# A change to a kernel

A Trainium2 kernel in raw Bass. Each change is traced through the code before it is run; then its result is given, and at the end why.

## The inputs

From the reference program:

~~~python
kernel_name = 'mk_adj_ffn_d1_adj_256_5d840a'
~~~

The reference program's inputs, by name, type and shape:

~~~text
x: float32 [4096, 256]
adj: int32 [4096, 4096]
L0_gnn_W: float32 [4, 256, 64]
L0_gnn_a: float32 [4, 128, 1]
L0_ffn_ln1_w: float32 [256]
L0_ffn_ln2_w: float32 [256]
L0_ffn_wq: float32 [256, 256]
L0_ffn_wk: float32 [128, 256]
L0_ffn_wv: float32 [128, 256]
L0_ffn_wo: float32 [256, 256]
L0_ffn_router_w: float32 [8, 256]
L0_ffn_w1: float32 [8, 682, 256]
L0_ffn_w2: float32 [8, 256, 682]
L0_ffn_w3: float32 [8, 682, 256]
~~~

## The kernel

This version passes the check below. Parts that the changes do not touch are left out, as marked.

~~~python
from contextlib import ExitStack
import numpy as np
import concourse.bass as bass
from concourse import mybir
P = 128
N = 4096
C = 256
KC = C // P
NT = N // P
CH = 512
NC = N // CH
TPC = CH // P
H = 4
D = C // H
DA = D + 1
PARTS = 3
GW = PARTS * DA
KV = 2
# ... lines 19 to 22 left out
MF = HID // P
MR = HID - MF * P
# ... lines 25 to 27 left out
TOK = 256
# ... lines 29 to 52 left out
    def sb(self, name, shape, dt=F32):
        return self.ctx.enter_context(self.nc.sbuf_tensor(name, shape, dt))
    def bank(self, name, dt=F32, banks=1):
        cols = banks * (512 if dt == F32 else 1024)
        return self.ctx.enter_context(self.nc.psum_tensor(name, [P, cols], dt))
    def sem(self, name):
        if not self.sems:
            self.ctx.callback(self.clear)
        self.sems.append(self.nc.alloc_semaphore(name=name))
        return self.sems[-1]
# ... lines 63 to 67 left out
        self.eng, self.sem, self.n = eng, sem, 0
# ... lines 69 to 72 left out
def spread(ap, axis, count):
    ap = ap.unsqueeze(axis)
    shape = list(ap.shape)
    shape[axis] = count
    return ap.to_broadcast(shape)
# ... lines 78 to 83 left out
    last = chain.eng.tensor_tensor(y, y, t, ALU.mult)
# ... lines 85 to 88 left out
def graph_prepare(nc, io, keep):
# ... lines 90 to 92 left out
    BW = TPC * H * DA
    GROUPS = ((0, 1), (1, 3), (3, 5), (5, 7), (7, 8))
    GROUP_AFTER = {0: 1, 2: 2, 4: 3, 6: 4}
    with ExitStack() as ctx:
# ... lines 97 to 99 left out
        val = space[:].rearrange("p (b n d) -> p b n d", b=3, d=DA)
# ... lines 101 to 107 left out
        ident = m.sb("gp_ident", [P, P])
# ... lines 109 to 117 left out
        wh = m.sb("gp_wh", [P, NT, H, DA])
# ... lines 119 to 159 left out
        def _(sp):
# ... lines 161 to 167 left out
            sp.dma_start(ident[:], io["ident"]).then_inc(loaded, 16)
# ... lines 169 to 177 left out
        def _(pool):
            pool.memset(wh[:, :, :, D:DA], 1.0).then_inc(set_up, 1)
# ... lines 180 to 186 left out
        def _(pe):
# ... lines 188 to 195 left out
            def turn(unit):
# ... lines 197 to 199 left out
                for it in range(TPC):
                    for k in range(KC):
                        last = pe.transpose(ps_t[k][:, it * P:(it + 1) * P], xn[:, it, k * P:(k + 1) * P], ident[:])
# ... lines 203 to 221 left out
            pe.transpose(ps_r[:, 0:P], s1c.rearrange("p h t -> p (h t)"), ident[:]).then_inc(s1_turned, 1)
# ... lines 223 to 228 left out
        def _(act):
# ... lines 230 to 233 left out
            def keep_turned(unit):
# ... lines 235 to 237 left out
                for k in range(KC):
                    act.activation(xt[unit % 2][:, k, :], ps_t[k][:], ACT.Copy).then_inc(xt_kept, 1)
            def keep_rows(unit):
                for pair in range(2):
# ... lines 242 to 244 left out
                    act.activation(wh[:, of, :, 0:D], got[:, :, 0:C].rearrange("p b (h d) -> p b h d", h=H), ACT.Copy).then_inc(wh_kept, 1)
                    act.activation(keep.s[:, of, :, :], got[:, :, C:C + 2 * H].rearrange("p b (s h) -> p b s h", s=2), ACT.Copy).then_inc(s_kept, 1)
# ... lines 247 to 258 left out
            def part(i):
                n, e = i // 2, i % 2
                return (keep.ge, keep.gf)[e][:, n * TPC * H:(n + 1) * TPC * H, :]
            for i in range(BLOCKS + 1):
                if i < BLOCKS:
                    act.wait_ge(val_done, i + 1)
                    act.activation(part(i)[:, :, 0:DA], val[:, i % 3], ACT.Copy).then_inc(hi_done, 1)
                if i == 0:
# ... lines 267 to 270 left out
                    act.activation(rows, ps_r[:, 0:P], ACT.Copy).then_inc(rows_kept, 1)
                else:
                    act.wait_ge(rest_done, i)
                    act.activation(part(i - 1)[:, :, DA:2 * DA], val[:, (i - 1) % 3], ACT.Copy).then_inc(mid_done, 1)
        @block.vector
        def _(dve):
# ... lines 277 to 311 left out
            dve.tensor_tensor(d2, s2, spread(ca[:], 1, NT), ALU.subtract).then_inc(exps_in, 1)
            chain.step(dve.tensor_tensor(u, s1, spread(ca[:], 1, NT), ALU.add))
# ... lines 314 to 316 left out
            def part(i):
# ... lines 318 to 320 left out
            for i in range(BLOCKS + 2):
                if i < BLOCKS:
# ... lines 323 to 328 left out
                    dve.tensor_tensor(val[:, i % 3], wh[:, tiles, :, :].rearrange("p t h d -> p (t h) d"),
                                      spread((e2, f2)[e][:, tiles, :].rearrange("p t h -> p (t h)"), 2, DA), ALU.mult).then_inc(val_done, 1)
                if 1 <= i <= BLOCKS:
                    dve.wait_ge(hi_done, i)
                    dve.tensor_tensor(val[:, (i - 1) % 3], val[:, (i - 1) % 3], part(i - 1)[:, :, 0:DA], ALU.subtract).then_inc(rest_done, 1)
                if i >= 2:
                    dve.wait_ge(mid_done, i - 1)
                    dve.tensor_tensor(part(i - 2)[:, :, 2 * DA:3 * DA], val[:, (i - 2) % 3], part(i - 2)[:, :, DA:2 * DA], ALU.subtract).then_inc(lo_done, 1)
# ... lines 337 to 350 left out
def graph_attention(nc, io, keep):
# ... lines 352 to 366 left out
    with ExitStack() as ctx:
# ... lines 368 to 374 left out
        te = m.sb("ga_te", [P, TPC, 2, DA])
        lone = m.sb("ga_lone", [P, TPC, 1])
        den = m.sb("ga_den", [P, TPC, 1])
        acc = [m.bank(f"ga_acc{b}", F32, TPC) for b in range(2)]
# ... lines 379 to 392 left out
        def _(pool):
# ... lines 394 to 400 left out
        def _(sp):
# ... lines 402 to 419 left out
        def _(pe):
            with pe.Fori(0, NC) as c:
                for h in range(H):
                    pe.wait_ge(acc_free, c * H + (h + 1))
                    for n in range(QH):
                        for r, (mask, ready, used, g) in enumerate(((pos, pos_done, pos_used, keep.ge), (neg, neg_done, neg_used, keep.gf))):
                            pe.wait_ge(ready, c * (H * QH) + (h * QH + n + 1))
                            for j in range(QUAD):
                                jt = QUAD * n + j
                                for it in range(TPC):
                                    last = pe.matmul(acc[h % 2][:, it * 512 + r * GW:it * 512 + (r + 1) * GW],
                                                     mask[:, n % MASKS, j, it * P:(it + 1) * P], g[:, jt * H + h, :],
                                                     start=jt == 0 and r == 0, stop=jt == NT - 1, skip_group_check=True)
                            last.then_inc(used, 1)
        @block.scalar
        def _(act):
# ... lines 436 to 453 left out
        def _(dve):
            def tail(g, k):
                c, h = g // H, g % H
                parts = acc[h % 2][:].rearrange("p (i c) -> p i c", i=TPC)
# ... lines 458 to 466 left out
                elif k == 2:
                    dve.wait_ge(steps, before + 1)
                    dve.wait_ge(acc_free, g + 3)
                    ins = dve.tensor_tensor(te[:], te[:], spread(keep.ef[:, c * TPC:(c + 1) * TPC, h, :], 3, DA), ALU.mult)
                elif k < 7:
# ... lines 472 to 474 left out
                    elif k == 4:
                        ins = dve.tensor_scalar(lone[:], te[:, :, 0, D:DA], 0.0, None, ALU.is_equal)
                    elif k == 5:
                        ins = dve.tensor_tensor(den[:], te[:, :, 0, D:DA], lone[:], ALU.add)
# ... lines 479 to 518 left out
            def tails_at(g, n, half):
                if g > 0:
                    for k in TAIL_AT.get((n, half), ()):
                        tail(g - 1, k)
# ... lines 523 to 533 left out
            for k in range(7 + 2 * TPC):
                tail(HEADS - 1, k)
def products(pe, out, lhs, rhs, start=True, stop=True, shared=False):
    n = len(lhs)
    for k in range(n):
        (lh, ll), (rh, rl) = lhs[k], rhs[k]
        pe.matmul(out, lh, rh, start=start and k == 0, stop=False, skip_group_check=shared)
        pe.matmul(out, lh, rl, start=False, stop=False, skip_group_check=shared)
        last = pe.matmul(out, ll, rh, start=False, stop=stop and k == n - 1, skip_group_check=shared)
    return last
def project_qkv(nc, io, keep):
    with ExitStack() as ctx:
        m = Pool(nc, ctx)
        y = keep.y
        va, ident = keep.va, keep.ident
# ... lines 549 to 582 left out
        y_done = m.sem("pq_y_done")
# ... lines 584 to 612 left out
        def moved_before(c):
            return 16 * sum(moves(k) for k in range(c % 2, c, 2))
        @block.sync
        def _(sp):
            def load_trig(c, b):
                sp.dma_start(trig[b][:], io["trig"][:, :, bass.ds(c * CH, CH)]).then_inc(trig_in[b], 16)
            def chunk(c, b, last):
# ... lines 620 to 624 left out
                high, low = rh[b], rl[b]
                for j in range(3):
                    sp.wait_ge(rh_done, c * 3 + (j + 1))
                    sp.wait_ge(rl_done, c * 3 + (j + 1))
                    if j == 0 and c < EARLY:
                        for w in range(2):
# ... lines 631 to 633 left out
                            sp.dma_start(keep.qb[n][0:D, :].bitcast(F32), low[head, 0, :].bitcast(F32)).then_inc(moved[b], 16)
                    elif j < 2:
                        sp.dma_start(io["q_high"][j * P:(j + 1) * P, at], high[:, j, :].bitcast(F32)).then_inc(moved[b], 16)
                        sp.dma_start(io["q_low"][j * P:(j + 1) * P, at], low[:, j, :].bitcast(F32)).then_inc(moved[b], 16)
                    else:
                        sp.dma_start(keep.ks0[0:D, at].bitcast(F32), high[0:D, 2, :].bitcast(F32)).then_inc(moved[b], 16)
                        sp.dma_start(keep.ks0[D:P, at].bitcast(F32), low[0:D, 2, :].bitcast(F32)).then_inc(moved[b], 16)
                        sp.dma_start(keep.kb0[0:D, at].bitcast(F32), high[0:D, 2, :].bitcast(F32)).then_inc(moved[b], 16)
                        sp.dma_start(io["k_high"][D:P, at], high[D:P, 2, :].bitcast(F32)).then_inc(moved[b], 16)
                        sp.dma_start(io["k_low"][D:P, at], low[D:P, 2, :].bitcast(F32)).then_inc(moved[b], 16)
            for q in range(len(PIECES_X)):
                of = slice(*PIECES_X[q])
                sp.dma_start(y[:, of, :], io["out"][0:N, :].rearrange("(t p) f -> p t f", p=P)[:, of, :]).then_inc(x1_in[q], 16)
                if q == 0:
                    sp.dma_start(raw, io["w_qkv"].rearrange("(k p) o -> p k o", p=P)).then_inc(loaded, 16)
                    sp.dma_start(ln1[:], io["ln1"]).then_inc(loaded, 16)
                    sp.dma_start(ident[:], io["ident"]).then_inc(loaded, 16)
# ... lines 651 to 655 left out
        def _(pool):
            pool.memset(va[:, :, :, D:DA].bitcast(F32), 1.0).then_inc(ones_set, 1)
            pool.memset(va[:, :, :, DA + D:VW].bitcast(F32), 0.0).then_inc(ones_set, 1)
            pool.wait_ge(ones_set, 2)
            pool.memset(keep.kb0[D:DA, :].bitcast(F32), 1.0).then_inc(ones_set, 1)
            for tile, name in ((keep.identb, "ident"), (keep.late_k, "late_k"), (keep.late_q, "late_q")):
# ... lines 662 to 665 left out
        def _(act):
            def high_part(c, b):
                act.wait_ge(turned, c + 1)
                for k in range(KC):
                    act.activation(hh[b][:, k, :], ps_t[k][:], ACT.Copy, scale=ln1[:, k:k + 1]).then_inc(hh_done, 1)
            def normalise(c):
                for it in range(TPC):
                    t = bass.ds(c * TPC + it, 1)
                    act.activation(y[:, t, :], y[:, t, :], ACT.Identity, scale=rstd[:, t], bias=shift[:, t]).then_inc(y_done, 1)
                for it in range(TPC):
                    t = bass.ds(c * TPC + it, 1)
                    act.wait_ge(y_done, c * TPC + (it + 1))
                    act.activation(hn[:, it:it + 1, :], y[:, t, :], ACT.Copy, scale=rstd2[:, t]).then_inc(hn_done, 1)
# ... lines 679 to 685 left out
            def chunk(c, b, last):
# ... lines 687 to 690 left out
                for j in range(3):
# ... lines 692 to 695 left out
                    act.activation(rh[b][:, j, :], ta[:, j, :], ACT.Copy).then_inc(rh_done, 1)
                act.wait_ge(v_done, c + 1)
                act.activation(va[:, bass.ds(c * TPC, TPC), :, 0:D].rearrange("p t g d -> p (t g) d"),
                               ps_v[:].rearrange("p (t g d) -> p (t g) d", g=KV, d=D), ACT.Copy).then_inc(vh_done, 1)
            act.wait_ge(loaded, 16 * LOADS)
            act.activation(wh[:], raw, ACT.Copy).then_inc(wh_done, 1)
# ... lines 702 to 707 left out
        def _(pe):
            def turn(c):
                pe.wait_ge(hn_done, c * TPC + TPC)
                for k in range(KC):
                    for it in range(TPC):
                        last = pe.transpose(ps_t[k][:, it * P:(it + 1) * P], hn[:, it, k * P:(k + 1) * P], ident[:])
# ... lines 714 to 740 left out
        def _(dve):
# ... lines 742 to 747 left out
            def chunk(c, b, last):
# ... lines 749 to 757 left out
                    dve.wait_ge(tb_done, c * 3 + (j + 1))
                    dve.wait_ge(ta_done, c * 3 + (j + 1))
                    dve.tensor_tensor(ta[:, j, :], ta[:, j, :], tb[:, j, :], ALU.add).then_inc(rope_done, 1)
                    dve.wait_ge(rope_done, c * 3 + (j + 1))
                    dve.wait_ge(rh_done, c * 3 + (j + 1))
                    dve.tensor_tensor(rl[b][:, j, :], ta[:, j, :], rh[b][:, j, :].bitcast(F32), ALU.subtract).then_inc(rl_done, 1)
                dve.wait_ge(vh_done, c + 1)
                vt = va[:, bass.ds(c * TPC, TPC), :, :].rearrange("p t g d -> p (t g) d")
                dve.tensor_tensor(vt[:, :, DA:DA + D], ps_v[:].rearrange("p (t g d) -> p (t g) d", g=KV, d=D),
                                  vt[:, :, 0:D].bitcast(F32), ALU.subtract).then_inc(vl_done, 1)
            def stats(t):
                for q in range(len(PIECES_X)):
                    if t == PIECES_X[q][0]:
                        dve.wait_ge(x1_in[q], 16)
                dve.bn_stats(st[:, t, :], y[:, t, :]).then_inc(stats_done, 1)
            def scales(g):
                of = slice(*GROUPS[g])
                dve.wait_ge(stats_done, of.stop)
                layer_norm_tail(chain, st[:, of, :], mu[:, of], var[:, of], tmp[:, of], var_done, mean_square[:, of])
                inverse_root(chain, var[:, of], root[:, of], rstd[:, of], tmp[:, of], root_done, g + 1)
                chain.step(dve.scalar_tensor_tensor(shift[:, of], mu[:, of], -1.0, rstd[:, of], ALU.mult, ALU.mult))
                chain.step(dve.tensor_tensor(mean_square[:, of], mean_square[:, of], rstd[:, of], ALU.mult))
                chain.step(dve.tensor_tensor(mean_square[:, of], mean_square[:, of], rstd[:, of], ALU.mult))
                dve.tensor_scalar(mean_square[:, of], mean_square[:, of], 1e-6, None, ALU.add).then_inc(ms_done, 1)
                inverse_root(chain, mean_square[:, of], root[:, of], rstd2[:, of], tmp[:, of], root2_done, g + 1, scales_done)
            for t in range(GROUPS[0][1]):
                stats(t)
            scales(0)
            dve.wait_ge(loaded, 16 * LOADS)
            dve.wait_ge(wh_done, 1)
            dve.tensor_tensor(wl[:], raw, wh[:].bitcast(F32), ALU.subtract).then_inc(wl_done, 1)
            for t in range(GROUPS[0][1], NT // 2):
                stats(t)
            low_part(0, 0)
            for t in range(NT // 2, NT):
                stats(t)
            scales(1)
            run(dve, chunk)
def sequence_attention(nc, io, keep):
    QB = 6
    SCORES_AHEAD = 2
    SPREAD_AHEAD = 5
# ... lines 800 to 805 stand in the diff
    ROUNDS = [(0, c, b) for c in range(NC) for b in range(2)] + [(1, c, b) for c in reversed(range(NC)) for b in range(2)]
    R = len(ROUNDS)
    first = [(n, it, kc, CH if kc < c else (it + 1) * P) for n, (_, c, _) in enumerate(ROUNDS) for it in range(TPC) for kc in range(c + 1)]
    second = [(n, kt, max(0, kt - c * TPC) * P) for n, (_, c, _) in enumerate(ROUNDS) for kt in range((c + 1) * TPC)]
    T = len(second)
    begin = [next(t for t in range(T) if second[t][0] == n) for n in range(R)] + [T]
    spread_at = {max(0, begin[n] - SPREAD_AHEAD): n for n in range(1, R)}
    def first_plan():
        due = [max(0, begin[n] - MAXIMA_AHEAD) if n != 2 else begin[n] - SPREAD_AHEAD - 1 for n in range(R)]
        now, left, plan = begin[2], 0.0, []
        for t in range(T):
            left += max([(begin[n + 1] - now) / (due[n] - t + 1) for n in range(2, R) if begin[n + 1] > now] or [0])
            some = min(int(left + 1e-6), T - now)
            left -= some
            plan.append(range(now, now + some))
            now += some
        return plan
# ... lines 823 to 828 stand in the diff
        ones = m.sb("sa_ones", [P, DA], F32R)
        zeros = m.sb("sa_zeros", [P, RW])
        ks = [keep.ks0, m.sb("sa_ks1", [P, N], F32R)]
        kb = [keep.kb0, m.sb("sa_kb1", [DA, N], F32R)]
        va = [keep.va[:, :, g, :] for g in range(KV)]
        EARLY = len(keep.qa)
        qa = keep.qa + [m.sb(f"sa_qa{b}", [P, CH], F32R) for b in range(EARLY, QB)]
        qb = keep.qb + [m.sb(f"sa_qb{b}", [DA, CH], F32R) for b in range(EARLY, QB)]
# ... lines 837 to 845 stand in the diff
        ps_s = [m.bank(f"sa_ps_s{b}") for b in range(3)]
        ps_y = m.bank("sa_ps_y")
        ps_m = m.bank("sa_ps_m")
        ps_x = m.bank("sa_ps_x")
        ones_set = m.sem("sa_ones_set")
        zeros_set = m.sem("sa_zeros_set")
        blanked = m.sem("sa_blanked")
        k_in = [m.sem(f"sa_k_in{w}") for w in range(len(PIECES_KV))]
        kb_set = m.sem("sa_kb_set")
        q_in = [m.sem(f"sa_q_in{b}") for b in range(QB)]
        scored = [m.sem(f"sa_scored{b}") for b in range(2)]
        part_max = [m.sem(f"sa_part_max{b}") for b in range(2)]
        max_done = m.sem("sa_max_done")
        diag_done = m.sem("sa_diag_done")
        spread_done = m.sem("sa_spread_done")
        shift_done = m.sem("sa_shift_done")
        full_scored = m.sem("sa_full_scored")
        exp_done = m.sem("sa_exp_done")
# ... lines 864 to 871 stand in the diff
        block = ctx.enter_context(nc.Block())
        @block.sync
        def _(sp):
            def load_k(w):
                at = slice(PIECES_KV[w][0] * CH, PIECES_KV[w][1] * CH)
                sp.dma_start(ks[1][0:D, at].bitcast(F32), io["k_high"][D:P, at]).then_inc(k_in[w], 16)
                sp.dma_start(ks[1][D:P, at].bitcast(F32), io["k_low"][D:P, at]).then_inc(k_in[w], 16)
                sp.dma_start(kb[1][0:D, at].bitcast(F32), io["k_high"][D:P, at]).then_inc(k_in[w], 16)
            def load_q(n):
                g, c, b = ROUNDS[n]
                head, at = slice((2 * g + b) * D, (2 * g + b + 1) * D), slice(c * CH, (c + 1) * CH)
                sp.dma_start(qa[n % QB][0:D, :].bitcast(F32), io["q_high"][head, at]).then_inc(q_in[n % QB], 16)
                sp.dma_start(qa[n % QB][D:P, :].bitcast(F32), io["q_high"][head, at]).then_inc(q_in[n % QB], 16)
                sp.dma_start(qb[n % QB][0:D, :].bitcast(F32), io["q_low"][head, at]).then_inc(q_in[n % QB], 16)
            for n in range(EARLY, QB):
                load_q(n)
            for n, (g, c, b) in enumerate(ROUNDS):
                if n == 4:
                    for w in range(len(PIECES_KV)):
                        load_k(w)
                sp.wait_ge(y_done, n + 1)
                col = (2 * g + b) * D
                sp.dma_start(io["ya"][c * CH:(c + 1) * CH, col:col + D].rearrange("(t p) d -> p t d", p=P), yo[n % 2][:]).then_inc(stored[n % 2], 16)
                if n + QB < R:
                    sp.wait_ge(p_used, begin[n + 1])
                    load_q(n + QB)
                if n in BLANKED_AT:
                    if n == BLANKED_AT.start:
                        sp.wait_ge(zeros_set, 1)
                    at = (n - BLANKED_AT.start) * BLANK
                    sp.dma_start(io["sorted_rows"][at:at + BLANK, :].rearrange("(p r) f -> p r f", p=P), spread(zeros[:], 1, BLANK // P)).then_inc(blanked, 16)
                if n == PREFETCHED_AT:
                    for tile, name in ((keep.wr, "w_r"), (keep.wo, "w_o"), (keep.ln2, "ln2"), (keep.plan, "plan")):
                        src = io[name].rearrange("(k p) o -> p k o", p=P) if name in ("w_r", "w_o") else io[name]
                        sp.dma_start(tile[:], src).then_inc(keep.loaded, 16)
                    for i in range(3):
                        c = NC - 1 - i
                        for b in range(2):
                            sp.wait_ge(stored[b], 16 * (ROUNDS.index((1, c, b)) // 2 + 1))
                        sp.dma_start(keep.ya[i][:], io["ya"][c * CH:(c + 1) * CH, :].rearrange("(t p) f -> p t f", p=P)).then_inc(keep.ya_in[i], 16)
            for b in range(2):
                sp.wait_ge(stored[b], 8 * R)
            sp.wait_ge(blanked, 16 * len(BLANKED_AT))
        @block.gpsimd
        def _(pool):
            pool.memset(ones[:].bitcast(F32), 1.0).then_inc(ones_set, 1)
            def diagonals(n):
                pool.wait_ge(max_done, n + 1)
                if n >= 2:
                    pool.wait_ge(spread_done, n - 1)
# ... lines 922 to 936 stand in the diff
                if f == begin[n]:
                    if n >= EARLY:
                        pe.wait_ge(q_in[n % QB], 48 * (n // QB + (1 if n % QB >= EARLY else 0)))
                    if g == 1:
                        pe.wait_ge(kb_set, 1)
                        for w, (lo, hi) in enumerate(PIECES_KV):
                            if lo <= c:
                                pe.wait_ge(k_in[w], 48)
                if f >= 2:
                    pe.wait_ge(part_max[f % 2], f // 2)
                ps = ps_n[f % 2]
                last = pe.matmul(ps[:, 0:cols], qa[n % QB][:, it * P:(it + 1) * P], ks[g][:, kc * CH:kc * CH + cols],
                                 start=True, stop=kc < c)
                if kc == c:
                    last = pe.matmul(ps[:, cols - P:cols], identb[:], late_k[:], start=False, stop=True)
                last.then_inc(scored[f % 2], 1)
            def spread_shift(n):
                pe.wait_ge(diag_done, TPC * (n + 1))
                if n > 0:
                    pe.wait_ge(shift_done, n)
                for it in range(TPC):
                    last = pe.matmul(ps_m[0:DA, it * P:(it + 1) * P], ones[:], dg[n % 2][:, it, :], start=True, stop=True)
                last.then_inc(spread_done, 1)
            def scores(t):
                n, kt, lo = second[t]
                g, c, _ = ROUNDS[n]
                if t == begin[n]:
                    pe.wait_ge(shift_done, n + 1)
                ps, keys = ps_s[t % 3], slice(kt * P, (kt + 1) * P)
                pe.matmul(ps[:, lo:CH], ks[g][:, keys], qa[n % QB][:, lo:CH], start=True, stop=False)
                last = pe.matmul(ps[:, lo:CH], kb[g][:, keys], qb[n % QB][:, lo:CH], start=False, stop=kt < c * TPC)
                if kt >= c * TPC:
                    last = pe.matmul(ps[:, lo:lo + P], identb[:], late_q[:], start=False, stop=True)
                last.then_inc(full_scored, 1)
            def weigh_high(t):
                n, kt, lo = second[t]
                g = ROUNDS[n][0]
# ... lines 974 to 994 stand in the diff
                    first_pass(f)
                if n == 0:
                    spread_shift(0)
            for t in range(SCORES_AHEAD):
                scores(t)
            for t in range(T):
                n = second[t][0]
                if t > 0:
                    weigh_low(t - 1)
                if t in spread_at:
                    spread_shift(spread_at[t])
                if t + SCORES_AHEAD < T:
                    scores(t + SCORES_AHEAD)
                for f in plan[t]:
                    first_pass(f)
                weigh_high(t)
                if n > 0 and t == begin[n] + 1:
                    turn_back(n - 1)
            weigh_low(T - 1)
            turn_back(R - 1)
        @block.scalar
        def _(act):
            def keep_shift(n):
                act.wait_ge(spread_done, n + 1)
                if n >= QB:
                    act.wait_ge(p_used, begin[n - QB + 1])
                act.activation(qb[n % QB][D:DA, :], ps_m[D:DA, :], ACT.Copy).then_inc(shift_done, 1)
            def keep_sums(n):
# ... lines 1023 to 1029 stand in the diff
                act.wait_ge(full_scored, t + 1)
                act.activation(ps_s[t % 3][:, lo:CH], ps_s[t % 3][:, lo:CH], ACT.Exp, scale=D ** -0.5).then_inc(exp_done, 1)
                if t - 1 in spread_at:
                    keep_shift(spread_at[t - 1])
                if n > 0 and t == begin[n] + 1:
                    keep_sums(n - 1)
# ... lines 1036 to 1043 stand in the diff
                n, it, kc, cols = first[f]
                dve.wait_ge(scored[f % 2], f // 2 + 1)
                dve.tensor_reduce(mx[n % 2][:, it, kc:kc + 1], ps_n[f % 2][:, 0:cols], AX.X, ALU.max).then_inc(part_max[f % 2], 1)
                if f in closes:
                    for w in range(2):
                        dve.wait_ge(part_max[w], (f + 2 - w) // 2)
                    if n >= 2:
                        dve.wait_ge(diag_done, TPC * (n - 1))
# ... lines 1052 to 1074 stand in the diff
    GROUPS = tuple((i,) for i in range(NC))
    G = len(GROUPS)
    closes = {chunks[-1]: g for g, chunks in enumerate(GROUPS)}
    def group_tiles(g):
        return slice(GROUPS[g][0] * TPC, (GROUPS[g][-1] + 1) * TPC)
    def size(g):
        return len(GROUPS[g]) * TPC
    def chunk_at(i):
        return NC - 1 - i
    MOST = max(size(g) for g in range(G))
    with ExitStack() as ctx:
        m = Pool(nc, ctx)
        y = keep.y
        ident, wo, wr, ln2, plan, ya, ya_in, loaded = (keep.ident, keep.wo, keep.wr, keep.ln2, keep.plan, keep.ya, keep.ya_in,
                                                       keep.loaded)
        woh = m.sb("jr_woh", [P, KC, C], F32R)
        wol = m.sb("jr_wol", [P, KC, C], F32R)
        wrh = m.sb("jr_wrh", [P, KC, E], F32R)
        wrl = m.sb("jr_wrl", [P, KC, E], F32R)
        before = m.sb("jr_before", [P, P], BF16)
        ones = m.sb("jr_ones", [P, P], BF16)
        pads = m.sb("jr_pads", [P, TT, RW])
        ah = [m.sb(f"jr_ah{b}", [P, KC, CH], F32R) for b in range(2)]
        al = [m.sb(f"jr_al{b}", [P, KC, CH], F32R) for b in range(2)]
        h2h = m.sb("jr_h2h", [P, KC, CH], F32R)
        h2l = m.sb("jr_h2l", [P, KC, CH], F32R)
        hn = m.sb("jr_hn", [P, NT, RW])
        junk = m.sb("jr_junk", [P, TPC, C])
        sq = m.sb("jr_sq", [P, NT])
        var = m.sb("jr_var", [P, NT])
        r2 = m.sb("jr_r2", [P, NT])
        root = m.sb("jr_root", [P, NT])
        tmp = m.sb("jr_tmp", [P, NT])
        lt = m.sb("jr_lt", [E, CH])
        lg = m.sb("jr_lg", [P, NT, E])
        w8 = m.sb("jr_w8", [P, MOST, E])
        one = m.sb("jr_one", [P, MOST])
        most = m.sb("jr_most", [P, MOST])
        total = m.sb("jr_total", [P, MOST])
        top = m.sb("jr_top", [P, MOST])
        pick = m.sb("jr_pick", [P, MOST, E])
        picks = m.sb("jr_picks", [P, 2, MOST, E])
        both = m.sb("jr_both", [P, 2, MOST, E])
        chosen = m.sb("jr_chosen", [P, NT, E], BF16)
        sofar = m.sb("jr_sofar", [P, E])
        added = m.sb("jr_added", [P, E])
# ... lines 1121 to 1137 left out
        ps_y = m.bank("jr_ps_y", F32, 2)
# ... lines 1139 to 1151 left out
        y_turned = m.sem("jr_y_turned")
# ... lines 1153 to 1179 left out
        def _(sp):
# ... lines 1181 to 1191 left out
        def _(pool):
# ... lines 1193 to 1220 left out
        def _(pe):
            def turn_ya(c):
# ... lines 1223 to 1225 left out
                for k in range(KC):
                    for it in range(TPC):
                        last = pe.transpose(ps_a[:, k * CH + it * P:k * CH + (it + 1) * P], ya[c % 3][:, it, k * P:(k + 1) * P], ident[:])
                last.then_inc(ya_turned, 1)
            def join(c):
# ... lines 1231 to 1234 left out
                for it in range(TPC):
                    tok = slice(it * P, (it + 1) * P)
                    last = products(pe, ps_y[:, it * C:(it + 1) * C], [(ah[c % 2][:, k, tok], al[c % 2][:, k, tok]) for k in range(KC)],
                                    [(woh[:, k, :], wol[:, k, :]) for k in range(KC)])
                last.then_inc(joined, 1)
            def turn_y(c):
# ... lines 1241 to 1243 left out
                for k in range(KC):
                    for it in range(TPC):
                        last = pe.transpose(ps_h[:, k * CH + it * P:k * CH + (it + 1) * P], y[:, chunk_at(c) * TPC + it, k * P:(k + 1) * P], ident[:])
                last.then_inc(y_turned, 1)
# ... lines 1248 to 1254 left out
            def turn_scores(c):
                pe.wait_ge(lt_kept, c + 1)
                for it in range(TPC):
                    last = pe.transpose(ps_l[:, it * E:(it + 1) * E], lt[:, it * P:(it + 1) * P], ident[0:E, 0:E])
                last.then_inc(lt_turned, 1)
            def rank(g):
# ... lines 1261 to 1266 left out
                for i in range(n - 1):
                    last = pe.matmul(out[:, i + 1:n, :], ones[:], spread(chosen[:, first + i, :], 1, n - 1 - i), start=False,
                                     stop=g == 0 and i == n - 2)
                if g > 0:
                    last = pe.matmul(out, ones[:], spread(sofar_b[g - 1][:], 1, n), start=False, stop=True)
# ... lines 1272 to 1296 left out
        def _(act):
            act.wait_ge(loaded, 16 * LOADS)
            act.activation(woh[:], wo[:], ACT.Copy).then_inc(high_done, 1)
            act.activation(wrh[:], wr[:], ACT.Copy).then_inc(high_done, 1)
            def high_part(c):
# ... lines 1302 to 1304 left out
                act.activation(ah[c % 2][:].rearrange("p k n -> p (k n)"), ps_a[:], ACT.Copy).then_inc(ah_done, 1)
            def keep_scores(c):
# ... lines 1307 to 1309 left out
                act.activation(lt[:], ps_l[0:E, :], ACT.Copy).then_inc(lt_kept, 1)
# ... lines 1311 to 1318 left out
            def high_rows(c):
                act.wait_ge(y_turned, c + 1)
                if c > 0:
                    act.wait_ge(scored, c)
                for k in range(KC):
                    act.activation(h2h[:, k, :], ps_h[:, k * CH:(k + 1) * CH], ACT.Copy, scale=ln2[:, k:k + 1]).then_inc(h2h_done, 1)
# ... lines 1325 to 1330 left out
            def rows(g):
                act.wait_ge(r2_done, g + 1)
                act.wait_ge(set_up, 3)
                for t in range(group_tiles(g).start, group_tiles(g).stop):
                    last = act.activation(hn[:, t, 0:C], y[:, chunk_at(t // TPC) * TPC + t % TPC, :], ACT.Copy, scale=r2[:, t:t + 1])
# ... lines 1336 to 1355 left out
            act.activation(keep.wh[0][:], keep.raw[0][:], ACT.Copy).then_inc(expert_high, 1)
        @block.vector
        def _(dve):
# ... lines 1359 to 1367 left out
            def add(c):
                dve.wait_ge(joined, c + 1)
                yt = y[:, chunk_at(c) * TPC:(chunk_at(c) + 1) * TPC, :]
                dve.tensor_tensor(yt, yt, ps_y[:].rearrange("p (t f) -> p t f", f=C), ALU.add).then_inc(y2_done, 1)
# ... lines 1372 to 1379 left out
            def best(g, weights, out):
                n, rank = size(g), spread(plan[:, RANK], 1, size(g))
                chain.step(dve.tensor_tensor(pick[:, 0:n], weights, spread(most[:, 0:n], 2, E), ALU.is_equal))
                chain.step(dve.tensor_tensor(pick[:, 0:n], pick[:, 0:n], rank, ALU.mult))
                chain.step(dve.tensor_reduce(one[:, 0:n], pick[:, 0:n], AX.X, ALU.max))
                chain.step(dve.tensor_tensor(out, spread(one[:, 0:n], 2, E), rank, ALU.is_equal))
# ... lines 1386 to 1388 left out
            def scale_scores(g):
# ... lines 1390 to 1398 left out
                chain.step(dve.tensor_tensor(lg[:, at, :], lg[:, at, :], spread(r2[:, at], 2, E), ALU.mult))
                chain.step(dve.tensor_reduce(most[:, 0:n], lg[:, at, :], AX.X, ALU.max))
            def choose(g):
# ... lines 1402 to 1404 left out
                dve.tensor_tensor(lg[:, at, :], lg[:, at, :], spread(most[:, 0:n], 2, E), ALU.subtract).then_inc(shifted, 1)
# ... lines 1406 to 1410 left out
                chain.step(dve.tensor_reduce(added[:], pick[:, 0:n].rearrange("p t e -> p e t"), AX.X, ALU.add))
                chain.step(dve.tensor_tensor(sofar[:], sofar[:], added[:], ALU.add))
                dve.tensor_copy(sofar_b[g][:], sofar[:]).then_inc(chosen_done, 1)
            def weigh(g):
                at, n = group_tiles(g), size(g)
                dve.wait_ge(exps_done, g + 1)
                chain.step(dve.tensor_reduce(total[:, 0:n], lg[:, at, :], AX.X, ALU.add))
                chain.step(dve.tensor_tensor(w8[:, 0:n], lg[:, at, :], pick[:, 0:n], ALU.mult))
                chain.step(dve.tensor_reduce(one[:, 0:n], w8[:, 0:n], AX.X, ALU.add))
                chain.step(dve.scalar_tensor_tensor(one[:, 0:n], total[:, 0:n], 1e-9, one[:, 0:n], ALU.mult, ALU.add))
                chain.step(dve.reciprocal(one[:, 0:n], one[:, 0:n]))
                dve.tensor_tensor(hn[:, at, C:C + E], w8[:, 0:n], spread(one[:, 0:n], 2, E), ALU.mult).then_inc(weights_done, 1)
                dve.wait_ge(weights_done, g + 1)
            def put(g):
                n = size(g)
                dve.wait_ge(ranked, g + 1)
                chain.step(dve.tensor_tensor(old[:, 0:n], ps_r[:, 0:n * E].rearrange("p (t e) -> p t e", e=E),
                                             spread(plan[:, REGION], 1, n), ALU.add))
                chain.step(dve.tensor_tensor(both[:, :, 0:n], picks[:, :, 0:n], spread(old[:, 0:n], 1, 2), ALU.mult))
# ... lines 1430 to 1459 left out
            chain.step(dve.tensor_tensor(over[:], spread(count[:], 2, NS), spread(plan[:, EDGES], 1, E), ALU.is_gt))
            chain.step(dve.tensor_reduce(slots[:], over[:], AX.X, ALU.add))
            chain.step(dve.tensor_tensor(sums[:], spread(slots[:], 1, E), plan[:, UPTO].rearrange("p (a b) -> p a b", b=E), ALU.mult))
            chain.step(dve.tensor_reduce(end[:], sums[:], AX.X, ALU.add))
            chain.step(dve.tensor_tensor(ended[:], spread(end[:], 1, SLOTS), spread(plan[:, SLOT], 2, E), ALU.is_le))
# ... lines 1465 to 1468 left out
            chain.step(dve.tensor_tensor(keep.own[:], spread(owner[:], 2, E), spread(plan[:, EXPERT], 1, SLOTS), ALU.is_equal))
# ... lines 1470 to 1472 left out
            chain.step(dve.tensor_tensor(ended[:], keep.own[:], spread(begun[:], 1, SLOTS), ALU.mult))
            chain.step(dve.tensor_reduce(base[:], ended[:], AX.X, ALU.add))
            chain.step(dve.tensor_tensor(ended[:], keep.own[:], spread(count[:], 1, SLOTS), ALU.mult))
# ... lines 1476 to 1478 left out
            chain.step(dve.tensor_tensor(valid[:], spread(room[:], 1, TT), spread(plan[:, PAD], 2, SLOTS), ALU.is_gt))
            chain.step(dve.scalar_tensor_tensor(valid[:], spread(base[:], 1, TT), -float(E * N), valid[:], ALU.add, ALU.mult))
            dve.scalar_tensor_tensor(keep.rows_at[:], valid[:], float(E * N), spread(plan[:, PAD], 2, SLOTS), ALU.add, ALU.add).then_inc(rows_known, 1)
# ... lines 1482 to 1488 left out
def experts(nc, io, keep):
# ... lines 1490 to 1493 left out
    BOTH = 64 + MR
    with ExitStack() as ctx:
        m = Pool(nc, ctx)
        ident, ln2 = keep.ident, keep.ln2
# ... lines 1498 to 1504 left out
        ph = [m.sb(f"ex_ph{b}", [P, 2, TOK], F32R) for b in range(3)]
        pl = [m.sb(f"ex_pl{b}", [P, 2, TOK], F32R) for b in range(3)]
# ... lines 1507 to 1510 left out
        ps_x = [m.bank(f"ex_ps_x{k}") for k in range(KC)]
# ... lines 1512 to 1525 left out
        ph_done = m.sem("ex_ph_done")
# ... lines 1527 to 1531 left out
        assert MT % 2 == 0
        def cols(mt):
            return P if mt < MF else 64 + MR
        def up_weights(w, j):
            first, last = 2 * j, 2 * j + 1
            lo, hi = first * 2 * P, last * 2 * P + (2 * P if last < MF else 64 + MR)
            return w[:, 0:KC * UPW].rearrange("p (k c) -> p k c", k=KC)[:, :, lo:hi]
# ... lines 1539 to 1543 left out
        def _(pool):
# ... lines 1545 to 1577 left out
        def _(pe):
            def turn(s):
# ... lines 1580 to 1582 left out
                for k in range(KC):
                    for it in range(TT):
                        last = pe.transpose(ps_x[k][:, it * P:(it + 1) * P], rows[s % RB][:, it, k * P:(k + 1) * P], ident[:])
# ... lines 1586 to 1605 left out
            def down(u):
# ... lines 1607 to 1613 left out
                for half in range(2):
                    mt = 2 * j + half
                    at = KC * UPW + mt * C
                    for it in range(TT):
                        tok, to = slice(it * P, (it + 1) * P), ps_o[:, it * C:(it + 1) * C]
                        if mt < MF:
                            last = products(pe, to, [(ph[u % 3][:, half, tok], pl[u % 3][:, half, tok])],
                                            [(keep.wh[b][:, at:at + C], keep.wl[b][:, at:at + C])], start=mt == 0 and it == 0, stop=False, shared=True)
                        else:
                            pe.matmul(to, ph[u % 3][:, half, tok], keep.wh[b][:, at:at + C], start=False, stop=False, skip_group_check=True)
                            last = pe.matmul(to, ph[u % 3][:, half, tok], keep.wl[b][:, at:at + C], start=False, stop=True, skip_group_check=True)
# ... lines 1625 to 1636 left out
        def _(act):
            def split_rows(s):
                act.wait_ge(turned, s + 1)
                for k in range(KC):
                    act.activation(xh[s % 2][:, k, :], ps_x[k][:, 0:TOK], ACT.Copy, scale=ln2[:, k:k + 1]).then_inc(xh_done, 1)
# ... lines 1642 to 1649 left out
            def high_part(u):
# ... lines 1651 to 1653 left out
                act.activation(ph[u % 3][:], prod[u % 2][:], ACT.Copy).then_inc(ph_done, 1)
            def split_weights(s, j):
# ... lines 1656 to 1660 left out
                act.activation(up_weights(keep.wh[b], j), up_weights(keep.raw[b], j), ACT.Copy).then_inc(high_split, 1)
                act.activation(down_weights(keep.wh[b], j), down_weights(keep.raw[b], j), ACT.Copy).then_inc(high_split, 1)
            def keep_out(s):
# ... lines 1664 to 1667 left out
                for it in range(TT):
                    act.activation(out[s % 2][:, it, :], ps_o[:, it * C:(it + 1) * C], ACT.Copy,
# ... lines 1670 to 1688 left out
        def _(dve):
            def split_rows(s):
                for k in range(KC):
                    dve.wait_ge(xh_done, s * KC + (k + 1))
                    last = dve.scalar_tensor_tensor(xl[s % 2][:, k, :], ps_x[k][:, 0:TOK], ln2[:, k:k + 1],
# ... lines 1694 to 1696 left out
                dve.tensor_tensor(mine[:], rows[s % RB][:, :, C:C + E], spread(keep.own[:, s, :], 1, TT), ALU.mult).then_inc(mine_done, 1)
# ... lines 1698 to 1711 left out
            def low_part(u):
                dve.wait_ge(ph_done, u + 1)
                if 2 * (u % UNITS) + 1 < MF:
                    dve.tensor_tensor(pl[u % 3][:], prod[u % 2][:], ph[u % 3][:].bitcast(F32), ALU.subtract).then_inc(pl_done, 1)
                else:
                    dve.tensor_tensor(pl[u % 3][:, 0, :], prod[u % 2][:, 0, :], ph[u % 3][:, 0, :].bitcast(F32), ALU.subtract)
                    low = ph[u % 3][64:BOTH, 1, :]
                    dve.tensor_tensor(low, prod[u % 2][64:BOTH, 1, :], low.bitcast(F32), ALU.subtract).then_inc(pl_done, 1)
# ... lines 1720 to 1746 left out
def build(nc, io):
# ... lines 1748 to 1761 left out
    with ExitStack() as ctx:
        g = Pool(nc, ctx)
        keep.y = g.sb("y", [P, NT, C])
        keep.ident = g.sb("ident_kept", [P, P])
# ... lines 1766 to 1776 left out
        with ExitStack() as attention:
            s = Pool(nc, attention)
            keep.va = s.sb("values", [P, NT, KV, VW], F32R)
            keep.ks0 = s.sb("keys_a", [P, N], F32R)
            keep.kb0 = s.sb("keys_b", [DA, N], F32R)
            keep.qa = [s.sb(f"queries_a{b}", [P, CH], F32R) for b in range(4)]
            keep.qb = [s.sb(f"queries_b{b}", [DA, CH], F32R) for b in range(4)]
# ... lines 1784 to 1797 left out
def lay_out(inputs):
# ... lines 1799 to 1803 left out
    wq, wk, wv = (given("L0_ffn_" + n).T for n in ("wq", "wk", "wv"))
# ... lines 1805 to 1826 left out
    cos, sin = np.cos(emb).T, np.sin(emb).T
# ... lines 1828 to 1839 left out
    arrays = {
        "x": given("x"),
        "adj": given("adj").T.reshape(NT, P, NC, CH).transpose(2, 1, 0, 3),
# ... lines 1843 to 1846 left out
        "ln1": given("L0_ffn_ln1_w").reshape(KC, P).T,
        "ln2": given("L0_ffn_ln2_w").reshape(KC, P).T,
        "w_o": given("L0_ffn_wo").T,
        "w_r": given("L0_ffn_router_w").T,
        "w_experts": w_experts.reshape(E * P, EW),
        "ident": np.eye(P, dtype=np.float32),
# ... lines 1853 to 1869 left out
~~~

## The check

Each version is built for the chip and then run in the instruction-level simulator with its race detector on. The run must end, and the outputs must be finite and agree with the reference within bounds. A version can fail by a data race, a semaphore race, a deadlock, NaN or inf, wrong values, a read of memory that it has not written, or a refusal by the build. The simulator fills memory that was never written with NaN and refuses most reads of bytes that still belong to an earlier tile. The race detector takes semaphore waits and drains, with what follows from them, as order. Queue order serves between TensorE's matmuls and transposes, except in the row-tile case below; on another engine it does not order a compute instruction's write after an earlier compute instruction's read, whatever the distance. It also counts as data races, when nothing orders them, two engines on one PSUM bank and 32-partition quadrant, reads included; two matmuls from different row tiles of one tiling mode into one bank and quadrant; and two Pool instructions in which different Q7 cores both read or both write the same 16 partitions, the cores being counted from each operand's start partition. A wait on an engine's compute instruction covers its earlier compute instructions. Most reads of SBUF or PSUM bytes last written under another tensor's name are refused, padding included.

## Change 1, to the kernel above

~~~diff
--- before.py
+++ after.py
@@ -800,6 +800,7 @@
     MAXIMA_AHEAD = 9
     BLANKED_AT = range(8, 24)
     PREFETCHED_AT = 26
+    ONE_PASS_OF = 3
     ONES_AFTER = 8
     BLANK = E * N // len(BLANKED_AT)
     PIECES_KV = ((0, 1), (1, 2), (2, 4), (4, 8))
@@ -823,6 +824,11 @@
     plan = first_plan()
     assert plan[-1].stop == T
     closes = {begin[n + 1] - 1: n for n in range(R)}
+    one_pass = [lo == 0 and kt % ONE_PASS_OF == 0 for _, kt, lo in second]
+    passes_to = [sum(one_pass[:t + 1]) for t in range(T)]
+    adds_to = [sum(one_pass[s] and s not in begin for s in range(t + 1)) for t in range(T)]
+    diagonals_at = {max(0, begin[n] - MAXIMA_AHEAD + 1) if n != 2 else begin[n] - SPREAD_AHEAD - 1: n for n in range(2, R)}
+    assert len(diagonals_at) == R - 2
     with ExitStack() as ctx:
         m = Pool(nc, ctx)
         identb, ident, late_k, late_q = keep.identb, keep.ident, keep.late_k, keep.late_q
@@ -837,9 +843,14 @@
         mx = [m.sb(f"sa_mx{b}", [P, TPC, NC]) for b in range(2)]
         m4 = [m.sb(f"sa_m4{b}", [P, TPC]) for b in range(2)]
         dg = [m.sb(f"sa_dg{b}", [P, TPC, P], F32R) for b in range(2)]
-        ph = [m.sb(f"sa_ph{b}", [P, CH], F32R) for b in range(3)]
+        ph = [m.sb(f"sa_ph{b}", [P, CH], F32R) for b in range(4)]
         pl = [m.sb(f"sa_pl{b}", [P, CH], F32R) for b in range(3)]
-        ysb = m.sb("sa_ysb", [DA, CH])
+        acc = m.sb("sa_acc", [P, CH])
+        part = [m.sb(f"sa_part{b}", [P, CH]) for b in range(2)]
+        tail = [m.sb(f"sa_tail{b}", [P, CH], F32R) for b in range(2)]
+        to_last = m.sb("sa_to_last", [P, DA], F32R)
+        total = m.sb("sa_total", [P, TPC, D])
+        ysb = m.sb("sa_ysb", [P, CH])
         rec = m.sb("sa_rec", [P, TPC])
         yo = [m.sb(f"sa_yo{b}", [P, TPC, D]) for b in range(2)]
         ps_n = [m.bank(f"sa_ps_n{b}") for b in range(2)]
@@ -864,8 +875,13 @@
         ph_done = m.sem("sa_ph_done")
         pl_done = m.sem("sa_pl_done")
         p_used = m.sem("sa_p_used")
+        scaled = m.sem("sa_scaled")
+        added = m.sem("sa_added")
+        last_set = m.sem("sa_last_set")
         y_kept = m.sem("sa_y_kept")
         y_turned = m.sem("sa_y_turned")
+        total_kept = m.sem("sa_total_kept")
+        total_done = m.sem("sa_total_done")
         rec_done = m.sem("sa_rec_done")
         y_done = m.sem("sa_y_done")
         stored = [m.sem(f"sa_stored{b}") for b in range(2)]
@@ -922,15 +938,37 @@
                 for it in range(TPC):
                     pool.tensor_scalar(dg[n % 2][:, it, :], ident[:], m4[n % 2][:, it:it + 1], -1.0, ALU.mult, ALU.mult).then_inc(diag_done, 1)
             pool.wait_ge(ones_set, 1)
-            for n in range(R):
+            def add_last(t):
+                n, kt, _ = second[t]
+                low = va[ROUNDS[n][0]][:, kt, 2 * DA - 2:2 * DA - 1].bitcast(F32)
+                weights, i = ph[t % 4][:].bitcast(F32), passes_to[t] - 1
+                is_first, is_last = t == begin[n], not any(one_pass[t + 1:begin[n + 1]])
+                to = tail[n % 2] if is_last else acc
+                if is_first and n >= 2:
+                    pool.wait_ge(p_used, begin[n - 1])
+                if i > 0:
+                    pool.wait_ge(scaled, i)
+                    pool.wait_ge(added, adds_to[t - 1])
+                pool.wait_ge(ph_done, t + 1)
+                pool.tensor_scalar(to[:] if is_first else part[i % 2][:], weights, low, 1.0, ALU.mult, ALU.mult).then_inc(scaled, 1)
+                if not is_first:
+                    pool.wait_ge(scaled, i + 1)
+                    pool.tensor_tensor(to[:], part[i % 2][:], acc[:], ALU.add).then_inc(added, 1)
+            for n in range(2):
                 diagonals(n)
-                if n == ONES_AFTER:
-                    pool.wait_ge(diag_done, TPC * (n + 1))
-                    pool.memset(kb[1][D:DA, :].bitcast(F32), 1.0).then_inc(kb_set, 1)
-                    pool.wait_ge(kb_set, 1)
+            for t in range(T):
+                if one_pass[t]:
+                    add_last(t)
+                if t in diagonals_at:
+                    diagonals(diagonals_at[t])
+                    if diagonals_at[t] == ONES_AFTER:
+                        pool.wait_ge(diag_done, TPC * (ONES_AFTER + 1))
+                        pool.memset(kb[1][D:DA, :].bitcast(F32), 1.0).then_inc(kb_set, 1)
+                        pool.wait_ge(kb_set, 1)
         @block.tensor
         def _(pe):
             pe.wait_ge(ones_set, 1)
+            pe.wait_ge(last_set, 2)
             def first_pass(f):
                 n, it, kc, cols = first[f]
                 g, c, _ = ROUNDS[n]
@@ -974,21 +1012,28 @@
                 if t == begin[n] and n > 0:
                     pe.wait_ge(y_kept, n)
                 pe.wait_ge(ph_done, t + 1)
+                if one_pass[t]:
+                    pe.matmul(ps_y[:, lo:CH], va[g][:, kt, 0:P], ph[t % 4][:, lo:CH], start=t == begin[n], stop=False, skip_group_check=True)
+                    return
                 out = ps_y[0:DA, lo:CH]
-                pe.matmul(out, va[g][:, kt, 0:DA], ph[t % 3][:, lo:CH], start=t == begin[n], stop=False)
-                pe.matmul(out, va[g][:, kt, DA:2 * DA], ph[t % 3][:, lo:CH], start=False, stop=False)
+                pe.matmul(out, va[g][:, kt, 0:DA], ph[t % 4][:, lo:CH], start=False, stop=False, skip_group_check=True)
+                pe.matmul(out, va[g][:, kt, DA:2 * DA], ph[t % 4][:, lo:CH], start=False, stop=False, skip_group_check=True)
             def weigh_low(t):
                 n, kt, lo = second[t]
                 g = ROUNDS[n][0]
+                if t + 1 == begin[n + 1]:
+                    pe.wait_ge(scaled, passes_to[t])
+                    pe.wait_ge(added, adds_to[t])
+                    pe.matmul(ps_y[0:DA, :], to_last[:], tail[n % 2][:], start=False, stop=False, skip_group_check=True)
                 pe.wait_ge(pl_done, t + 1)
                 pe.matmul(ps_y[0:DA, lo:CH], va[g][:, kt, 0:DA], pl[t % 3][:, lo:CH], start=False,
-                          stop=t + 1 == begin[n + 1]).then_inc(p_used, 1)
+                          stop=t + 1 == begin[n + 1], skip_group_check=True).then_inc(p_used, 1)
             def turn_back(n):
                 pe.wait_ge(y_kept, n + 1)
                 if n > 0:
                     pe.wait_ge(y_done, n)
                 for it in range(TPC):
-                    last = pe.transpose(ps_x[:, it * DA:(it + 1) * DA], ysb[:, it * P:(it + 1) * P], ident[0:DA, 0:DA])
+                    last = pe.transpose(ps_x[:, it * P:(it + 1) * P], ysb[:, it * P:(it + 1) * P], ident[:])
                 last.then_inc(y_turned, 1)
             for n in range(2):
                 for f in range(begin[n], begin[n + 1]):
@@ -1023,7 +1068,12 @@
                 act.wait_ge(p_used, begin[n + 1])
                 if n > 0:
                     act.wait_ge(y_turned, n)
-                act.activation(ysb[:], ps_y[0:DA, :], ACT.Copy).then_inc(y_kept, 1)
+                act.activation(ysb[:], ps_y[:], ACT.Copy).then_inc(y_kept, 1)
+            def keep_total(n):
+                act.wait_ge(y_turned, n + 1)
+                if n > 0:
+                    act.wait_ge(y_done, n)
+                act.activation(total[:], ps_x[:].rearrange("p (t d) -> p t d", d=P)[:, :, 0:D], ACT.Copy).then_inc(total_kept, 1)
             keep_shift(0)
             for t in range(T):
                 n, kt, lo = second[t]
@@ -1036,8 +1086,13 @@
                 act.wait_ge(exp_done, t + 1)
                 if t >= 3:
                     act.wait_ge(p_used, t - 2)
-                act.activation(ph[t % 3][:, lo:CH], ps_s[t % 3][:, lo:CH], ACT.Copy).then_inc(ph_done, 1)
+                if t >= 4:
+                    act.wait_ge(scaled, passes_to[t - 4])
+                act.activation(ph[t % 4][:, lo:CH], ps_s[t % 3][:, lo:CH], ACT.Copy).then_inc(ph_done, 1)
+                if n > 0 and t == begin[n] + 2:
+                    keep_total(n - 1)
             keep_sums(R - 1)
+            keep_total(R - 1)
         @block.vector
         def _(dve):
             def maximum(f):
@@ -1052,23 +1107,29 @@
                     dve.tensor_reduce(m4[n % 2][:], mx[n % 2][:, :, 0:ROUNDS[n][1] + 1], AX.X, ALU.max).then_inc(max_done, 1)
             def finish(n):
                 dve.wait_ge(y_turned, n + 1)
-                px = ps_x[:, 0:TPC * DA].rearrange("p (t d) -> p t d", d=DA)
+                px = ps_x[:].rearrange("p (t d) -> p t d", d=P)
                 dve.reciprocal(rec[:].unsqueeze(2), px[:, :, D:DA]).then_inc(rec_done, 1)
+                dve.wait_ge(total_kept, n + 1)
+                dve.tensor_tensor(total[:, :, 0:D - 1], total[:, :, 0:D - 1], px[:, :, DA:P], ALU.add).then_inc(total_done, 1)
                 dve.wait_ge(rec_done, n + 1)
+                dve.wait_ge(total_done, n + 1)
                 if n >= 2:
                     dve.wait_ge(stored[n % 2], 16 * (n // 2))
-                dve.tensor_tensor(yo[n % 2][:], px[:, :, 0:D], spread(rec[:], 2, D), ALU.mult).then_inc(y_done, 1)
+                dve.tensor_tensor(yo[n % 2][:], total[:], spread(rec[:], 2, D), ALU.mult).then_inc(y_done, 1)
             dve.memset(zeros[:], 0.0).then_inc(zeros_set, 1)
+            dve.memset(to_last[:].bitcast(F32), 0.0).then_inc(last_set, 1)
+            dve.wait_ge(last_set, 1)
+            dve.memset(to_last[:, D - 1:D].bitcast(F32), 1.0).then_inc(last_set, 1)
             for f in range(begin[2]):
                 maximum(f)
             for t in range(T):
                 n, kt, lo = second[t]
                 dve.wait_ge(ph_done, t + 1)
-                dve.tensor_tensor(pl[t % 3][:, lo:CH], ps_s[t % 3][:, lo:CH], ph[t % 3][:, lo:CH].bitcast(F32),
+                dve.tensor_tensor(pl[t % 3][:, lo:CH], ps_s[t % 3][:, lo:CH], ph[t % 4][:, lo:CH].bitcast(F32),
                                   ALU.subtract).then_inc(pl_done, 1)
                 for f in plan[t]:
                     maximum(f)
-                if n > 0 and t == begin[n] + 2:
+                if n > 0 and t == begin[n] + 3:
                     finish(n - 1)
             finish(R - 1)
 def join_and_route(nc, io, keep):
~~~

### Trace

1. Hunks in diff order.
- Constant `ONE_PASS_OF = 3`.
- Tables `one_pass`, `passes_to`, `adds_to`, `diagonals_at`, with an assert.
- Buffers: `ph` goes from 3 to 4 slots; new `acc`, `part`, `tail`, `to_last`, `total`; `ysb` becomes 128 partitions.
- Semaphores: `scaled`, `added`, `last_set`, `total_kept`, `total_done`.
- Pool: `add_last` added; `diagonals` interleaved by t.
- PE: 128-column one-pass matmul, `to_last` matmul, full 128x128 turn back into `ps_x`.
- ACT: `keep_sums` copies all of `ps_y`; new `keep_total` reads `ps_x`; `ph` slot wait.
- DVE: `finish` reworked, `to_last` memsets, `finish` moved to `begin[n] + 3`.

2. Arithmetic of the one-pass product. D=64 and DA=65. A row of `va` holds high 0:64, one at 64, low 65:129 and zero at 129. `va[g][:, kt, 0:P]` yields rows 0..63 high, row 64 the sum, and rows 65..127 low 0..62. Only low 63 is missing, at column 128, which is `2 * DA - 2`. `add_last` multiplies that column by the weights, and `to_last`, with ones in column D-1=63, sums over keys into row 63. `total[:, :, 0:D - 1]` (63 columns) takes `px[:, :, DA:P]` (63 columns). Values agree.

3. Does the first product of every round cover the 128 rows? kt=0 gives lo=0 and 0 % 3 = 0, so `one_pass[begin[n]]` is always true and `start=t == begin[n]` writes [128, 512]. Later 65-row matmuls without start find their bits set over quadrants 0 to 2; the Trainium skill's PSUM page keeps bits per quadrant and column, so they add. All 128 rows that `ysb` copies are written.

4. `add_last` slots. Round 0 (c=0, t 0..3): only t=0 has lo=0, so it is first and last and writes `tail[0]` directly, with no add. In round 2 (c=1, t 8..15), kt 0 and 3 have lo=0; kt 6 has lo=256 and is excluded. t=8 writes `acc`; t=11 writes `part[i % 2]`, then `tail[0]`. Could `part` or `acc` be overwritten under a reader? `pool.wait_ge(scaled, i)` and `pool.wait_ge(added, adds_to[t - 1])` finish every earlier Pool access. For `tail[0]`, `pool.wait_ge(p_used, begin[n - 1])` covers weigh_low of t=3, which PE issues after the `to_last` matmul. Closed.

5. `ph` with four slots. ACT at t rewrites the slot of t-4. `p_used >= t - 2` covers weigh_low(t-3), hence weigh_high(t-4) and, through `pl_done`, the DVE read. Pool's read is covered by `scaled >= passes_to[t - 4]`. Each read of `ph` in weigh_high, `add_last` and the subtraction uses `t % 4`. `one_pass` has lo=0, so Pool reads a fully written tile.

6. Can Pool deadlock with the rest? begin = 0, 4, 8, 16, 24. `diagonals_at`: n=2 at 2, n=3 at 8, n=4 at 16. At the end, round lengths 8, 8, 4, 4 give T-24, T-16 and T-12 for the last three rounds, distinct, so the assert holds. PE needs diagonals(2) at iteration 3 (`spread_at` 8-5). Pool reaches it after `add_last(0)` and waits `max_done` 3, due in plan index 2 at the latest; PE issues those first passes before its iteration 3. For n=3, maxima are due at 7, Pool is at 8, the spread at 11. The round-end wait on `scaled` and `added` in weigh_low needs only older t. No cycle.

7. `last_set`: DVE increments to 1, waits for it, sets column 63 and increments to 2; PE waits 2. The overlapping memsets are ordered.

8. Operand legality. Pool reads and writes only SBUF here (`ph`, `va`, `part`, `acc`, `tail`). DVE's add has one PSUM input. `tail` and `to_last` are F32R, as `dg` and `ones` are. The SBUF growth is about 13 KiB per partition; the whole total depends on left-out lines.

9. `ps_x` readers. ACT now reads it in `act.activation(total[:], ps_x[:]...)` after `act.wait_ge(y_turned, n + 1)`. DVE reads it in `dve.reciprocal(rec[:].unsqueeze(2), px[:, :, D:DA])` after `dve.wait_ge(y_turned, n + 1)`; `dve.wait_ge(total_kept, n + 1)` comes only after that reciprocal. The bank is the same, over all 128 partitions. The Trainium skill's PSUM page says a ScalarE read with a VectorE read on one bank and quadrant raises `PSUM_COLLISION`.

10. Does anything else order the two in the loop? Middle trip n=2: ACT calls keep_total(1) at t=10, after its `ph` of t=10. DVE calls finish(1) at t=11, after `dve.wait_ge(ph_done, t + 1)` = 12. The twelfth `ph_done` comes from ACT's `ph` of t=11, issued after keep_total(1), and a wait on an engine's compute instruction covers its earlier compute instructions. So inside the loop the reads are ordered, which explains the move from +2 to +3. Shortest round: t = begin+3 is still in that round, so this also holds.

11. Last trip, n = R-1 = 31. ACT leaves its loop and runs `keep_sums(R - 1)`, then `keep_total(R - 1)`: it waits `y_turned` 32 and `y_done` 31, then reads `ps_x`. DVE leaves its loop and runs `finish(R - 1)`: it waits `y_turned` 32, then the reciprocal reads `ps_x`. Its last `ph_done` wait was T, met by an ACT instruction before keep_total(31). `y_done` 31 comes from finish(30), before this reciprocal. ACT has no wait on `rec_done`, and DVE's `total_kept` wait comes too late. Both engines are released by the same PE increment, so nothing orders the two reads.

12. Remaining places. DVE's second `ps_x` read, the add, follows `total_kept`, so it is ordered. turn_back rewriting `ps_x` waits `y_done`, which through `total_kept` covers ACT's read. `total` is rewritten only after `y_done`. `yo` and `stored` are unchanged.

13. Weighing. Arithmetic, slots and progress hold in the printed lines. The one fault is the tail call: the ACT copy and the DVE reciprocal on the `ps_x` bank in round 31 have no ordering between them on any schedule. The forecast is a data race reported as a PSUM bank conflict.

Verdict before the run: it fails with a data race (chance of passing: 6 in 100).

### Result

The version failed with a data race.

~~~text
PsumBankConflict: PSUM bank conflict (core 0): Activation READ(sa_ps_x) and the earlier DVE READ(sa_ps_x) both use PSUM bank 7, partitions 0-31, and nothing orders them: the earlier instruction is DVE instruction #2670 and engine Activation is only synchronized with DVE instructions through #2669.
Prior Instruction I-21748 : DVE Reciprocal wait:S[sa_y_turned]>=32 out=[dt.float32@sa_rec_set:[[4, 128], [1, 4]]] in=[dt.float32@sa_ps_x_set+64:[[512, 128], [128, 4]]]  update:S[sa_rec_done]++1
Current Instruction I-19064 : ACT Activation wait:S[sa_y_done]>=31 out=[dt.float32@sa_total_set:[[256, 128], [1, 256]]] in=[dt.float32@sa_ps_x_set:[[512, 128], [128, 4], [1, 64]], 0, 1, 0] func=ActivationFunctionType.Copy  update:S[sa_total_kept]++1
~~~

## Trying a fix

Step 11 found this race: in round 31 the DVE reciprocal, instruction #2670, and the ACT copy in `keep_total` share bank 7, while ACT is synchronized with DVE only through #2669. The repair must order them; the existing `total_kept` wait does so when placed before the reciprocal.

~~~diff
--- before.py
+++ after.py
@@ -1109,6 +1109,6 @@
                 dve.wait_ge(y_turned, n + 1)
                 px = ps_x[:].rearrange("p (t d) -> p t d", d=P)
+                dve.wait_ge(total_kept, n + 1)
                 dve.reciprocal(rec[:].unsqueeze(2), px[:, :, D:DA]).then_inc(rec_done, 1)
-                dve.wait_ge(total_kept, n + 1)
                 dve.tensor_tensor(total[:, :, 0:D - 1], total[:, :, 0:D - 1], px[:, :, DA:P], ALU.add).then_inc(total_done, 1)
                 dve.wait_ge(rec_done, n + 1)
~~~

Both DVE reads of `ps_x` now follow the ACT copy in every round. `keep_total(n)` waits only for `y_turned` n + 1 and `y_done` n, neither of which comes from `finish(n)`, so the moved wait closes no cycle. No count or buffer changes. The remaining risk is wrong values or a refusal that the race report cut off; the arithmetic and slots recounted in the trace make that unlikely. Chance of passing: 94 in 100.

The patched version passed the check.

The run confirms that, with the wait moved, the check finds no race, deadlock or wrong value; the patched version was not run on a chip. The patch cures the fault and keeps the change whole. It gives up only the overlap of the reciprocal with the ACT copy, which the bank rule forbids. The first `y_turned` wait is now implied by `total_kept`. The printed lines show no other place to mend.

## Why change 1 failed

The check counts two engines on one PSUM bank and 32-partition quadrant, with nothing that orders them, as a data race, reads included, and the Trainium skill's page on PSUM gives the same rule for the chip. Before the change, in the printed lines, only DVE read `ps_x`.

A chip would be exposed too: that page reports `PSUM_COLLISION`, with mostly wrong data, when ScalarE and VectorE reads overlap. This kernel was not run there.

The trace in hindsight. Step 11 decided it, and step 10 explained why the report falls on the tail and not on an earlier round.

The recount holds: `diagonals_at` at 2, 8, 16 and at T-24, T-16, T-12; one-pass products of round 2 at t=8 and t=11; about 13 KiB of growth per partition.

The patched version keeps everything else of the change, so its pass also bears out steps 4 to 6 as far as the check goes. Step 8 left the SBUF total to left-out lines; the build took it.

To carry over. When a second engine starts to read or write a PSUM bank and quadrant that another engine uses, check that a wait, direct or through a chain of waits, orders the two accesses in every call, the one after the loop included, since a loop wait such as `ph_done` can order the in-loop calls by accident of placement.
